# Path of the sparse per-node accumulators through DRAM: block stores in rank order and a gather by rank on the way back

A Trainium2 kernel in raw Bass, reviewed for correctness before it was run.

## The reference

~~~python
import numpy as np
import jax
import jax.numpy as jnp
def _softmax(x, axis=-1):
    return jax.nn.softmax(x, axis=axis)
def _gelu(x):
    return jax.nn.gelu(x, approximate=True)
def _silu(x):
    return jax.nn.silu(x)
def _sigmoid(x):
    return jax.nn.sigmoid(x)
def _layernorm(x, axis=-1, eps=1e-05):
    m = jnp.mean(x, axis=axis, keepdims=True)
    v = jnp.var(x, axis=axis, keepdims=True)
    return (x - m) / jnp.sqrt(v + eps)
def _scatter_add(tgt, idx, src, axis=0):
    return tgt.at[idx].add(src)
def _segment_sum(src, seg, n):
    return jax.ops.segment_sum(src, seg, n)
kernel_name = 'mk_gnn_preln_d1_gnn_r8_3820fc'
def setup_inputs(seed: int=0):
    np.random.seed(seed)
    _w = jnp.asarray
    def _rec_inputs():
        import jax
        import jax.numpy as jnp
        _gk = jax.random.key(seed)
        x = -0.0005121 + 1.001 * jax.random.normal(jax.random.fold_in(_gk, 1), (6250, 64), jnp.float32)
        _s = jax.random.randint(jax.random.fold_in(_gk, 2), (100000,), 0, 6250, jnp.int32)
        _d = jax.random.randint(jax.random.fold_in(_gk, 3), (100000,), 0, 6250, jnp.int32)
        _loop = jnp.arange(6250, dtype=jnp.int32)
        src = jnp.concatenate([_s, _d, _loop])
        dst = jnp.concatenate([_d, _s, _loop])
        _o = jnp.argsort(dst, stable=True)
        src = src[_o]
        dst = dst[_o]
        edge_attr_4 = -0.0005303 + 1.00001 * jax.random.normal(jax.random.fold_in(_gk, 12), (206250, 4), jnp.float32)
        return (x, src, dst, edge_attr_4)
    x, src, dst, edge_attr_4 = _rec_inputs()
    def _L0_gnn_setup():
        import jax, jax.numpy as jnp
        import numpy as np
        import math
        N_NODES = 6250
        N_EDGES = 62500
        HIDDEN = 64
        N_LAYERS = 4
        DELTA = 2.5
        N_AGG = 6
        N_SCALE = 3
        EPS_BN = 1e-05
        def _batchnorm(x, gamma, beta):
            mu = jnp.mean(x, axis=0)
            var = jnp.mean(jnp.square(x - mu), axis=0)
            return (x - mu) * jax.lax.rsqrt(var + EPS_BN) * gamma + beta
        def _pna_layer(h, src, dst, WM, bM, WU, bU, g_t, b_t, Wmix, bmix, g_o, b_o):
            n = h.shape[0]
            msg = jnp.concatenate([h[src], h[dst]], axis=1) @ WM + bM
            deg = jax.ops.segment_sum(jnp.ones(src.shape[0], h.dtype), dst, num_segments=n)
            denom = jnp.maximum(deg, 1.0)[:, None]
            s = jax.ops.segment_sum(msg, dst, num_segments=n)
            mean = s / denom
            mean_sq = jax.ops.segment_sum(msg * msg, dst, num_segments=n) / denom
            var = jax.nn.relu(mean_sq - mean * mean)
            std = jnp.sqrt(var + 1e-30)
            has = (deg > 0)[:, None]
            mx = jnp.where(has, jax.ops.segment_max(msg, dst, num_segments=n), 0.0)
            mn = jnp.where(has, jax.ops.segment_min(msg, dst, num_segments=n), 0.0)
            agg = jnp.concatenate([mean, mx, mn, std, var, s], axis=1)
            logD = jnp.log(deg + 1.0)[:, None]
            amp = logD / DELTA
            att = jnp.where(logD > 0, DELTA / jnp.where(logD > 0, logD, 1.0), 0.0)
            h_neigh = jnp.concatenate([agg, agg * amp, agg * att], axis=1)
            hu = jnp.concatenate([h, h_neigh], axis=1) @ WU + bU
            hu = hu * (1.0 / math.sqrt(n))
            hbn = _batchnorm(hu, g_t, b_t)
            hm = jax.nn.leaky_relu(hbn @ Wmix + bmix, 0.01)
            out = hm + h
            return jax.nn.relu(_batchnorm(out, g_o, b_o)) + h
        key = jax.random.key(seed)
        ks = jax.random.split(key, 12)
        d = HIDDEN
        L = N_LAYERS
        din_u = (N_AGG * N_SCALE + 1) * d
        return {'node_feat': jax.random.normal(ks[0], (N_NODES, d), jnp.float32), 'edge_feat': jax.random.normal(ks[1], (N_EDGES, 4), jnp.float32), 'edge_src': jax.random.randint(ks[2], (N_EDGES,), 0, N_NODES, jnp.int32), 'edge_dst': jax.random.randint(ks[3], (N_EDGES,), 0, N_NODES, jnp.int32), 'WM': jax.random.normal(ks[4], (L, 2 * d, d), jnp.float32) / math.sqrt(2 * d), 'bM': jnp.zeros((L, d), jnp.float32), 'WU': jax.random.normal(ks[5], (L, din_u, d), jnp.float32) / math.sqrt(din_u), 'bU': jnp.zeros((L, d), jnp.float32), 'gamma_t': jnp.ones((L, d), jnp.float32), 'beta_t': jnp.zeros((L, d), jnp.float32), 'Wmix': jax.random.normal(ks[6], (L, d, d), jnp.float32) / math.sqrt(d), 'bmix': jnp.zeros((L, d), jnp.float32), 'gamma_o': jnp.ones((L, d), jnp.float32), 'beta_o': jnp.zeros((L, d), jnp.float32)}
    _L0_gnn_all = _L0_gnn_setup()
    _L0_gnn_in = {k: v for k, v in _L0_gnn_all.items() if k in ('WM', 'bM', 'WU', 'bU', 'gamma_t', 'beta_t', 'Wmix', 'bmix', 'gamma_o', 'beta_o')}
    del _L0_gnn_all
    return {'x': x, 'src': src, 'dst': dst, 'edge_attr_4': edge_attr_4, 'L0_gnn_WM': _L0_gnn_in['WM'], 'L0_gnn_bM': _L0_gnn_in['bM'], 'L0_gnn_WU': _L0_gnn_in['WU'], 'L0_gnn_bU': _L0_gnn_in['bU'], 'L0_gnn_gamma_t': _L0_gnn_in['gamma_t'], 'L0_gnn_beta_t': _L0_gnn_in['beta_t'], 'L0_gnn_Wmix': _L0_gnn_in['Wmix'], 'L0_gnn_bmix': _L0_gnn_in['bmix'], 'L0_gnn_gamma_o': _L0_gnn_in['gamma_o'], 'L0_gnn_beta_o': _L0_gnn_in['beta_o']}
def reference(x, src, dst, edge_attr_4, L0_gnn_WM, L0_gnn_bM, L0_gnn_WU, L0_gnn_bU, L0_gnn_gamma_t, L0_gnn_beta_t, L0_gnn_Wmix, L0_gnn_bmix, L0_gnn_gamma_o, L0_gnn_beta_o):
    import jax
    import jax.numpy as jnp
    def _L0_gnn_ref(node_feat, edge_feat, edge_src, edge_dst, WM, bM, WU, bU, gamma_t, beta_t, Wmix, bmix, gamma_o, beta_o):
        import jax, jax.numpy as jnp
        import numpy as np
        import math
        N_NODES = 6250
        N_EDGES = 62500
        HIDDEN = 64
        N_LAYERS = 4
        DELTA = 2.5
        N_AGG = 6
        N_SCALE = 3
        EPS_BN = 1e-05
        def _batchnorm(x, gamma, beta):
            mu = jnp.mean(x, axis=0)
            var = jnp.mean(jnp.square(x - mu), axis=0)
            return (x - mu) * jax.lax.rsqrt(var + EPS_BN) * gamma + beta
        def _pna_layer(h, src, dst, WM, bM, WU, bU, g_t, b_t, Wmix, bmix, g_o, b_o):
            n = h.shape[0]
            msg = jnp.concatenate([h[src], h[dst]], axis=1) @ WM + bM
            deg = jax.ops.segment_sum(jnp.ones(src.shape[0], h.dtype), dst, num_segments=n)
            denom = jnp.maximum(deg, 1.0)[:, None]
            s = jax.ops.segment_sum(msg, dst, num_segments=n)
            mean = s / denom
            mean_sq = jax.ops.segment_sum(msg * msg, dst, num_segments=n) / denom
            var = jax.nn.relu(mean_sq - mean * mean)
            std = jnp.sqrt(var + 1e-30)
            has = (deg > 0)[:, None]
            mx = jnp.where(has, jax.ops.segment_max(msg, dst, num_segments=n), 0.0)
            mn = jnp.where(has, jax.ops.segment_min(msg, dst, num_segments=n), 0.0)
            agg = jnp.concatenate([mean, mx, mn, std, var, s], axis=1)
            logD = jnp.log(deg + 1.0)[:, None]
            amp = logD / DELTA
            att = jnp.where(logD > 0, DELTA / jnp.where(logD > 0, logD, 1.0), 0.0)
            h_neigh = jnp.concatenate([agg, agg * amp, agg * att], axis=1)
            hu = jnp.concatenate([h, h_neigh], axis=1) @ WU + bU
            hu = hu * (1.0 / math.sqrt(n))
            hbn = _batchnorm(hu, g_t, b_t)
            hm = jax.nn.leaky_relu(hbn @ Wmix + bmix, 0.01)
            out = hm + h
            return jax.nn.relu(_batchnorm(out, g_o, b_o)) + h
        del edge_feat
        h = node_feat
        for i in range(N_LAYERS):
            h = _pna_layer(h, edge_src, edge_dst, WM[i], bM[i], WU[i], bU[i], gamma_t[i], beta_t[i], Wmix[i], bmix[i], gamma_o[i], beta_o[i])
        return h
    h = jnp.maximum(_layernorm(x, axis=-1), 0.0)
    x = x + _L0_gnn_ref(h, edge_attr_4, src, dst, L0_gnn_WM, L0_gnn_bM, L0_gnn_WU, L0_gnn_bU, L0_gnn_gamma_t, L0_gnn_beta_t, L0_gnn_Wmix, L0_gnn_bmix, L0_gnn_gamma_o, L0_gnn_beta_o)
    return x
_drawn_inputs = setup_inputs
def setup_inputs(seed=0):
    import zlib
    import numpy as np
    out = dict(_drawn_inputs(seed))
    spreads = {'L0_gnn_bM': (0.0, 0.453),
     'L0_gnn_bU': (0.0, 0.8),
     'L0_gnn_gamma_t': (1.0, 0.2),
     'L0_gnn_beta_t': (0.0, 0.362),
     'L0_gnn_bmix': (0.0, 0.317),
     'L0_gnn_gamma_o': (1.0, 0.2),
     'L0_gnn_beta_o': (0.0, 0.1)}
    factors = {}
    for name, (base, spread) in spreads.items():
        noise = np.random.default_rng([zlib.crc32(name.encode()), seed]).standard_normal(out[name].shape)
        drawn = base * np.exp(spread * noise) if base else spread * noise
        out[name] = jnp.asarray(drawn.astype(out[name].dtype))
    for name, factor in factors.items():
        out[name] = (out[name] * factor).astype(out[name].dtype)
    return out
~~~

## The kernel before

This version passed the check below.

Parts that the change does not touch are left out, as marked.

~~~python
import math
from contextlib import ExitStack
import concourse.bass as bass
from concourse import mybir
F32, I32, I16, BF16 = mybir.dt.float32, mybir.dt.int32, mybir.dt.int16, mybir.dt.bfloat16
ALU = mybir.AluOpType
ACT = mybir.ActivationFunctionType
AX = mybir.AxisListType
ds = bass.ds
P = 128
N = 6250
E = 206250
D = 64
LAYERS = 4
AGGS = 6
DELTA = 2.5
EPS = 1e-5
HUGE = 3.0e38
NP = 125
TILES = 50
HALF = 25
FC = HALF * NP
BATCH = 4
BATCHES = -(-HALF // BATCH)
WIDE = BATCH * NP
STEPS = [slice(m * WIDE, min((m + 1) * WIDE, FC)) for m in range(BATCHES)]
BLOCK = 550
BLOCKS = E // BLOCK
SEARCHES = TILES + 1
PICKED = [0, 6, 17, 34, SEARCHES]
FOUND_FIRST = 40
ROUND = 64
WIN_STEP, WIN = 16, ROUND + 16
WINDOWS = E // WIN_STEP + 1
WIN_DIRECT = (E - WIN) // WIN_STEP + 1
TAIL0 = WIN_DIRECT * WIN_STEP
TAIL_REAL = E - TAIL0
TAIL = (WINDOWS - WIN_DIRECT - 1) * WIN_STEP + WIN
LIST = TILES * ROUND
CH = 482
NCH = 13
QP = CH * NCH
BLOCK_W = 9 * D // 2
RING = 5
STREAM, GROUPS = 5, TILES // RING
BLOCK_BITS = -(1 << 23) + 0xFF80
GB = RING * CH
EBLK = 3
VROWS = TILES // 2
SEL = 64 + VROWS - 1
RT = TILES
TT = RT + 1
DUMMY = RT
ACCW = 4 * D
def planned():
# ... lines 56 to 63 left out
    plan = []
    for t in range(RT):
        c = 0
        while c < ROUND:
# ... lines 68 to 73 left out
PLAN = planned()
ROUNDS = PLAN[0]
WIDTH = [sum(c > r for c in PLAN) for r in range(ROUNDS)]
FIRST = [sum(WIDTH[:r]) for r in range(ROUNDS + 1)]
STATIC = FIRST[ROUNDS]
GC, RING_G = 3, 5
BY_ROUND = [(r, t, min(GC, WIDTH[r] - t)) for r in range(ROUNDS) for t in range(0, WIDTH[r], GC)]
SPREAD = [(k + 0.5) / len(part) for part in ([g for g in BY_ROUND if g[2] > 1], [g for g in BY_ROUND if g[2] == 1])
          for k in range(len(part))]
COL_GROUPS = [g for _, g in sorted(zip(SPREAD, sorted(BY_ROUND, key=lambda g: g[2] == 1)))]
LEAD = [g for g in COL_GROUPS if g[1] >= HALF][:14]
COL_GROUPS = LEAD + [g for g in COL_GROUPS if g not in LEAD]
SLOT_COLS = [sum(w for _, _, w in COL_GROUPS[b::RING_G]) for b in range(RING_G)]
COL_SPAN = (56, 580)
AHEAD = 12
LAST_GROUP = [max((g for g, (_, t0, w) in enumerate(COL_GROUPS) if t0 <= t < t0 + w), default=-1) for t in range(RT)]
REST = RT * ROUND
BINS = ROUND + 4
COUNTING = P
BIG_TILES = -(-(E // (ROUND + 1)) // P)
BIG_GROUP = 4
BT = BINS * TILES
SCAN_CHUNKS = 8
SCAN = BT // SCAN_CHUNKS
PAY = D + 4
W_BB, W_U0, W_MIX, W_BM, W_U, W_COL = 0, 128, 256, 384, 448, 1024
W_ALL = W_COL + 6
C_BMIX, C_GT, C_BT, C_GO, C_BO, C_BU = (W_COL + i for i in range(6))
PAIRS = [(1, 2), (0, 5), (3, 4)]
M_GROUPS = [(0, 4, 8), (4, 10, 24), (10, 16, 32), (16, 23, 40), (23, HALF, TILES)]
REST_LOADS = 6 + 6 + 12 + 1
# ... lines 105 to 111 left out
ORDER = [s for m in range(BATCHES) for s in blocks_of(m)]
BATCH_AT = [m for m in range(BATCHES) for _ in blocks_of(m)]
def build(nc, x, src, dst, WM, bM, WU, bU, gamma_t, beta_t, Wmix, bmix, gamma_o, beta_o, out):
    assert E == BLOCKS * BLOCK and BLOCKS <= 512 and N == NP * TILES
    assert BT == SCAN * SCAN_CHUNKS and SCAN <= 512 and QP >= N
    windows = nc.dram_tensor("windows", (WINDOWS, WIN), I32).ap()
    pos_d = nc.dram_tensor("pos_d", (RT * P, PAY), I32).ap()
    table = nc.dram_tensor("table", (N, 2 * D), F32).ap()
    left = nc.dram_tensor("left", (RT * P, ACCW), F32).ap()
    ohd = nc.dram_tensor("ohd", (NCH * GROUPS, NP + 1, GB), BF16).ap()
    vd = nc.dram_tensor("vd", (TILES, QP), BF16).ap()
    dense_d = nc.dram_tensor("dense_d", (2, P, QP), F32).ap()
    table3 = table.rearrange("(p i) f -> p i f", i=TILES)
    left3 = left[0:N, :].rearrange("(p i) f -> p i f", i=TILES)
    x3 = x.rearrange("(p i) f -> p i f", i=TILES)
    out3 = out.rearrange("(p i) f -> p i f", i=TILES)
    with ExitStack() as ctx:
        def sb(name, shape, dt=F32):
            return ctx.enter_context(nc.sbuf_tensor(name, shape, dt))
        def sem(name):
            return ctx.enter_context(nc.semaphore(name))
        accL = sb("accL", [P, TT * ACCW])
        split = sb("split", [P, TILES, 3, 3 * D], BF16)
        RE = sb("RE", [P, (STREAM + 2) * GB // 2])
        scr = sb("scr", [P, 3136])
        hT = sb("hT", [P, FC])
        rows = sb("rows", [P, 16, 2 * D])
        lists = sb("lists", [P, RT * PAY], I32)
        CNT = sb("CNT", [P, RT])
        W = sb("W", [P, W_ALL])
        WAB = sb("WAB", [P, LAYERS, P])
        ident = sb("ident", [P, P])
        fold = sb("fold", [P, P])
        HD = sb("HD", [P, TILES, 2])
        AA = sb("AA", [P, TILES, 2])
        RDEN = sb("RDEN", [P, TILES])
        nid = sb("nid", [P, RT], I32)
        DEGr = sb("DEGr", [P, RT])
        first_r = sb("first_r", [P, RT])
        idx = sb("idx", [P, 1], I32)
        blank_row = sb("blank_row", [1, 3 * 2 * D], BF16)
# ... lines 153 to 163 left out
        bank = [ctx.enter_context(nc.psum_tensor(f"bank{i}", [P, 512], F32)) for i in range(8)]
        G, SB = [bank[2 + i] for i in range(RING)], bank[7]
        TPS, UPS, BPS = [bank[0], bank[1]], [bank[4], bank[5]], bank[6]
        HPS = [UPS[k][:, 6 * D:6 * D + NP] for k in range(2)]
        FPS = [bank[k][:, 0:3 * NP] for k in (2, 3, 7)]
# ... lines 169 to 172 left out
        BK = [back[:, b * GB:(b + 1) * GB] for b in range(STREAM)]
        VB = [back[:, b * GB:(b + 1) * GB] for b in range(STREAM, STREAM + 2)]
# ... lines 175 to 177 left out
        HUT = scr[:, 0:FC]
        T = accL[:, 0:TILES * 2 * D].rearrange("p (a j f) -> p a j f", a=2, j=HALF)
        acc3 = accL[:, :].rearrange("p (t f) -> p t f", f=ACCW)
        OT = accL[:, 6500:6500 + FC]
        Z = accL[:, 9700:9700 + FC]
        spl = split[:, :, :, :].rearrange("p (a j) k w -> p a j k w", a=2)
        rest_r = aggb[:, 0:BATCH * 2 * P]
        ring = rows[:, 0:RING_G * GC, :]
        flat_split = split[:, :, :, :].rearrange("p s k w -> p (s k w)").bitcast(F32)
        MT, ST = (flat_split[:, k * BLOCK_W * HALF:k * BLOCK_W * HALF + 2 * FC] for k in range(2))
# ... lines 188 to 194 left out
        SQ = flat_rows[:, 750:1006].rearrange("p (a f) -> p a f", a=2)
        mq = [flat_rows[:, 1006 + 256 * k:1262 + 256 * k].rearrange("p (a f) -> p a f", a=2) for k in range(2)]
        hu = [flat_rows[:, 1518 + 128 * k:1646 + 128 * k] for k in range(2)]
        BS = flat_rows[:, 1774:1902].rearrange("p (a f) -> p a f", a=2)
# ... lines 199 to 202 left out
        XF = flat_split[:, 0:LIST].rearrange("p (a j f) -> p a j f", a=2, j=HALF)
        OUTB = flat_split[:, LIST:2 * LIST].rearrange("p (a j f) -> p a j f", a=2, j=HALF)
# ... lines 205 to 218 left out
        LEN = small(TILES)
# ... lines 220 to 229 left out
        SELW = small((SEL + P + 1) // 2).bitcast(BF16)
# ... lines 231 to 250 left out
        WINB = accL[:, w0:w0 + TILES * WIN].rearrange("p (t w) -> p t w", w=WIN).bitcast(I32)
        KA, KB = accL[:, 0:LIST], accL[:, LIST:2 * LIST]
        tmpA, tmpB = accL[:, 2 * LIST:3 * LIST], accL[:, 3 * LIST:4 * LIST]
        XN = flat_split[:, 0:LIST].rearrange("p (t f) -> p t f", f=D)
# ... lines 255 to 257 left out
        KF = flat_split[:, 2 * LIST:3 * LIST]
        code = flat_split[:, 0:LIST // 2].bitcast(BF16)
        half_w = (FC + 1) // 2
        EB = [RE[:, k * half_w:(k + 1) * half_w].bitcast(BF16) for k in range(EBLK)]
        VI = flat_split[:, LIST:LIST + FC].bitcast(I32)
        scale_v = row_i[:, 0:1].bitcast(F32)
        codeT, V = (RE[:, k * half_w:(k + 1) * half_w].bitcast(BF16) for k in (EBLK, EBLK + 1))
        PAYB = accL[:, 9600:9600 + TILES * PAY].bitcast(I32).rearrange("p (t f) -> p t f", f=PAY)
# ... lines 266 to 290 left out
        S = {n: sem(n) for n in names}
        blk_s = [sem(f"found{i}") for i in range(7)]
        col_g = blk_s[0:RING_G]
        SEARCHED = [16 * len(range(b, SEARCHES, 7)) for b in range(RING_G)]
# ... lines 295 to 314 left out
        BIG_STEPS = 17
        @block.sync
        def _(sp):
            with nc.allow_non_contiguous_dma(reason="one sample of each block"):
                sp.dma_start(samples_i[0:1, :], bass.AP(dst.tensor, 0, [[E, 1], [BLOCK, BLOCKS]])).then_inc(S["ld_smp"], 16)
            sp.wait_ge(S["dve_c"], 1)
            for a in range(2):
# ... lines 322 to 324 left out
            sp.dma_start(tail_i[0:1, 0:TAIL_REAL], src[TAIL0:E].rearrange("(p f) -> p f", p=1)).then_inc(S["tail_ld"], 16)
            sp.dma_start(windows[0:even, :], bass.AP(src.tensor, 0, [[WIN_STEP, even], [1, WIN]])).then_inc(S["win_st"], 16)
            sp.dma_start(windows[even:WIN_DIRECT, :],
                         bass.AP(src.tensor, even * WIN_STEP, [[WIN_STEP, WIN_DIRECT - even], [1, WIN]])).then_inc(S["win_st"], 16)
            sp.wait_ge(S["tail_ld"], 16)
            for i in range(WINDOWS - WIN_DIRECT):
# ... lines 331 to 418 left out
        def _(act):
# ... lines 420 to 434 left out
            act.wait_ge(S["a"], 2)
            nc.scalar.activation(key[:, :], c2[:, 0:TILES], ACT.Sqrt, bias=epsc, scale=1.0 / D).then_inc(S["a"], 1)
            act.wait_ge(S["h0_done"], 2)
            for t in range(TILES):
# ... lines 439 to 458 left out
            with act.Fori(0, LAYERS) as l:
# ... lines 460 to 611 left out
                for r in STEPS[0:3]:
                    nc.scalar.activation(OT[:, r], OT[:, r], ACT.Relu, bias=c_bias, scale=c_scale).then_inc(S["r_done"], 1)
        @block.gpsimd
        def _(pool):
            nc.gpsimd.iota(ndi[:, :], pattern=[[1, SEARCHES]], base=0, channel_multiplier=TILES).then_inc(S["pool_c"], 1)
            nc.gpsimd.iota(binsi[:, :], pattern=[[1, COUNTING]], base=0, channel_multiplier=0).then_inc(S["pool_c"], 1)
            pool.wait_ge(S["dve_c"], 1)
            nc.gpsimd.affine_select(out=ident[:, :], in_=onesf[:, 0:P], compare_op=ALU.is_equal, fill=0.0, base=0,
                                    pattern=[[-1, P]], channel_multiplier=1).then_inc(S["pool_c"], 1)
            nc.gpsimd.iota(row_i[:, 0:1], pattern=[[0, 1]], base=0, channel_multiplier=1).then_inc(S["pool_c"], 1)
            nc.gpsimd.affine_select(out=below_f[:, :], in_=onesf[:, 0:P], compare_op=ALU.is_ge, fill=0.0, base=0,
                                    pattern=[[-1, P]], channel_multiplier=1).then_inc(S["pool_c"], 1)
            for i in range(SEARCHES):
                if i in PICKED:
                    pool.wait_ge(S["c1_done"], PICKED.index(i) + 1)
                if i >= 7:
                    pool.wait_ge(S["c2_done"], i - 6)
                nc.gpsimd.indirect_dma_start(found[:, i % 7, :], None, dst.rearrange("(n b) -> n b", b=BLOCK),
                                             bass.IndirectOffsetOnAxis(ap=blki[:, i:i + 1], axis=0)).then_inc(blk_s[i % 7], 16)
            pool.wait_ge(S["win_ready"], 1)
            pool.wait_ge(S["win_st"], 16 * (2 + WINDOWS - WIN_DIRECT))
            for t in range(TILES):
                if t == FOUND_FIRST:
                    pool.wait_ge(S["win_ready"], 2)
                nc.gpsimd.indirect_dma_start(WINB[:, t, :], None, windows,
                                             bass.IndirectOffsetOnAxis(ap=win_i[:, t:t + 1], axis=0)).then_inc(win_g[t // 10], 16)
            pool.wait_ge(S["rank_done"], 1)
            pool.wait_ge(S["paid"], 1)
            for i in range(TILES):
                nc.gpsimd.indirect_dma_start(pos_d, bass.IndirectOffsetOnAxis(ap=rank_i[:, i:i + 1], axis=0),
                                             PAYB[:, i, :], None).then_inc(S["sc_pos"], 16)
            pool.wait_ge(S["sc_pos"], 16 * TILES)
            nc.gpsimd.dma_start(lists[:, :], pos_d.rearrange("(p t) f -> p (t f)", t=RT)).then_inc(S["pos_ld"], 16)
            pool.wait_ge(S["turns_done"], 1)
            more = pool.value_load(extra[0:1, 0:1], min_val=0, max_val=E // ROUND)
            rest = pool.value_load(turns[0:1, 0:1], min_val=0, max_val=REST)
            with pool.Fori(0, LAYERS) as l:
# ... lines 649 to 651 left out
                    ins.then_inc(S["cleared"], 1)
                    wait(pool, "cleared", l * 3 + cleared[0])
                wait(pool, "split_done", finished(l, 1))
                late = acc3[:, HALF:TT, :]
                cleared_by(nc.gpsimd.memset(late[:, :, 0:2 * D], 0.0))
                cleared_by(nc.gpsimd.memset(late[:, :, 2 * D:3 * D], -HUGE))
                cleared_by(nc.gpsimd.memset(late[:, :, 3 * D:4 * D], HUGE))
                pool.wait_ge(S["pos_ld"], 16)
                wait(pool, "tab_st", (l + 1) * (32 * BATCHES))
                NG = len(COL_GROUPS)
                first, last = COL_SPAN
                fetched = 0
                def scatter(t, signal):
                    nc.gpsimd.indirect_dma_start(left, bass.IndirectOffsetOnAxis(ap=lists[:, t * PAY + D:t * PAY + D + 1], axis=0),
                                                 acc3[:, t, :], None).then_inc(S[signal], 16)
                to_scatter = sorted(range(RT), key=lambda t: LAST_GROUP[t])
                for g, (r, t, w) in enumerate(COL_GROUPS):
                    b = g % RING_G
                    fetched += w
                    wait(pool, "joined", l * NG + g + 1)
                    wait(pool, "g_ready", l * (NCH * TILES) + first + fetched * (last - first) // STATIC - AHEAD)
                    for k in range(w):
                        c = (t + k) * PAY + r
                        nc.gpsimd.indirect_dma_start(ring[:, b * GC + k, :], None, table,
                                                     bass.IndirectOffsetOnAxis(ap=lists[:, c:c + 1], axis=0)).then_inc(col_g[b], 16)
                    done = [t for t in to_scatter if LAST_GROUP[t] + RING_G <= g][:1]
                    for t in done:
                        if t < HALF:
                            wait(pool, "acc_ready", l * 3 + 3)
                        scatter(t, "lf_sc")
                        to_scatter.remove(t)
                wait(pool, "joined", (l + 1) * NG + RING_G)
                for t in to_scatter:
                    scatter(t, "lf_sc")
                with pool.If(rest > 0):
                    with pool.Fori(0, rest) as i:
                        wait(pool, "idx_ready", l * rest + i + RT + 1)
                        nc.gpsimd.indirect_dma_start(rows[:, 0, :], None, table,
                                                     bass.IndirectOffsetOnAxis(ap=idx[:, 0:1], axis=0)).then_inc(S["gathered"], 16)
                    wait(pool, "added", (l + 1) * rest + RT + 1)
                    for t in range(RT):
                        scatter(t, "lf_rest")
                    wait(pool, "lf_rest", (l + 1) * (16 * RT))
                with pool.If(more > 0):
                    with pool.Fori(0, more) as k:
                        with pool.Fori(0, BIG_TILES) as t:
                            n = (l * more + k) * BIG_TILES + t
                            wait(pool, "big_ready", n + 1)
                            nc.gpsimd.indirect_dma_start(big[0], None, windows,
                                                         bass.IndirectOffsetOnAxis(ap=big_win, axis=0)).then_inc(S["big_found"], 16)
                            with pool.Fori(0, ROUND // BIG_GROUP) as q:
                                wait(pool, "big_next", n * (ROUND // BIG_GROUP) + q + 1)
                                for c in range(BIG_GROUP):
                                    nc.gpsimd.indirect_dma_start(rows[:, c, :], None, table,
                                                                 bass.IndirectOffsetOnAxis(ap=big_idx[:, c:c + 1], axis=0)).then_inc(S["big_rows"], 16)
                            wait(pool, "big_added", (n + 1) * ROUND + 1)
                            nc.gpsimd.inc_swdge_sem([S["big_found"], S["big_rows"]], [16, 16 * ROUND], mode="sub")
                            pool.sem_inc(S["big_reset"])
                    for t in range(RT):
                        scatter(t, "lf_more")
                    wait(pool, "lf_more", (l + 1) * (16 * RT))
                wait(pool, "lf_sc", (l + 1) * (16 * RT))
                for g in range(5):
                    for a in range(2):
                        nc.gpsimd.dma_start(Lv[0:NP, a, 5 * g:5 * g + 5, :],
                                            left3[:, a * HALF + 5 * g:a * HALF + 5 * g + 5, :]).then_inc(l_ld[g], 16)
        @block.vector
        def _(dve):
            step = chained(dve, "v")
            bcast = lambda v, shape: v.to_broadcast(shape)
            L3 = [P, TILES, ROUND]
            def as3(v):
                return v.rearrange("p (t j) -> p t j", j=ROUND)
            nc.vector.memset(onesf[:, :], 1.0)
            nc.vector.memset(ones_bf[:, :], 1.0)
            nc.vector.memset(tail_i[0:1, :], 0)
            nc.vector.memset(oneh, 1.0)
            nc.vector.memset(W[:, :], 0.0)
# ... lines 730 to 747 left out
            def pick_blocks(g):
                dve.wait_ge(S["c1_ps"], PICKED[g + 1])
                r = slice(PICKED[g], PICKED[g + 1])
                step(nc.vector.tensor_scalar(c1[:, r], c1[:, r], 0.5, 0.5 * BLOCKS - 1.0, ALU.mult, ALU.add))
                step(nc.vector.tensor_scalar(c1[:, r], c1[:, r], 0.0, None, ALU.max))
                nc.vector.tensor_copy(blki[:, r], c1[:, r]).then_inc(S["c1_done"], 1)
            pick_blocks(0)
            for w in sorted(set(WIDTH)):
                nc.vector.memset(first_f[0:1, ROUND - ROUNDS + WIDTH[::-1].index(w):ROUND - WIDTH.index(w)], float(w))
            if ROUNDS < ROUND:
# ... lines 758 to 788 left out
            nc.vector.nop().then_inc(S["big_added"], 1)
            nc.vector.nop().then_inc(S["gathered"], 16 * RT)
            nc.vector.nop().then_inc(S["idx_ready"], RT)
            nc.vector.nop().then_inc(S["added"], RT + 1)
            nc.vector.nop().then_inc(S["tops"], 1)
            nc.vector.nop().then_inc(S["joined"], RING_G)
            nc.vector.nop().then_inc(S["s_evac"], 1)
            nc.vector.nop().then_inc(S["w_free"], 1)
# ... lines 797 to 822 left out
            for k in range(4):
                nc.vector.tensor_scalar(offb[:, k, :], start_i[:, :], 8 >> k, None, ALU.bitwise_and)
            nc.vector.tensor_reduce(LT2[:, :], deg[:, :], AX.X, ALU.max).then_inc(S["big_mx"], 1)
            dve.wait_ge(S["ld_x"], 32)
            mean = c1[:, 0:TILES]
# ... lines 828 to 845 left out
            for g in range(5):
# ... lines 847 to 854 left out
                if g == 1:
                    dve.wait_ge(S["a"], 3)
                    step(nc.vector.reciprocal(key[:, :], key[:, :]))
                    nc.vector.tensor_tensor(mean, mean, key[:, :], ALU.mult).then_inc(S["h0_done"], 1)
            half_up = 12582912.0
            def rounded(o):
# ... lines 861 to 911 left out
            def of_block():
# ... lines 913 to 918 left out
                nc.vector.tensor_scalar(EB[k % EBLK][:, 0:2 * half_w], codeT[:, 0:2 * half_w], 2.0 ** (s - 61), 2.0 ** (s - 62),
                                        ALU.min, ALU.max).then_inc(S["e_ready"], 1)
                made[0] += 1
            stage = [0]
# ... lines 923 to 949 left out
            for m, r in enumerate(STEPS):
                dve.wait_ge(S["v_int"], m + 1)
                nc.vector.tensor_scalar(VI[:, r], VI[:, r], P - 1, None, ALU.bitwise_and).then_inc(S["v_low"], 1)
            nc.vector.tensor_scalar(key[:, :], cnt[:, :], -1.0, float(ROUND + 1), ALU.mult, ALU.add)
            step(nc.vector.tensor_scalar(own[:, :], deg[:, :], float(ROUND), None, ALU.is_le))
            nc.vector.tensor_scalar(c1[:, 0:TILES], nd[:, 0:TILES], float(N), float(ROUND + 2), ALU.is_ge, ALU.mult)
            step(nc.vector.tensor_tensor(key[:, :], key[:, :], own[:, :], ALU.mult))
            step(nc.vector.tensor_tensor(key[:, :], key[:, :], c1[:, 0:TILES], ALU.max))
            hot = onehot.rearrange("p (c i) -> p c i", i=TILES)
            nc.vector.tensor_tensor(hot, bcast(key.unsqueeze(1), [P, BINS, TILES]),
                                    bcast(binsf[:, 0:BINS].unsqueeze(2), [P, BINS, TILES]), ALU.is_equal).then_inc(S["hot_done"], 1)
            for k in range(SCAN_CHUNKS):
# ... lines 962 to 968 left out
            rounded(tops_f[0:1, :])
            step(nc.vector.tensor_tensor(tops_f[0:1, :], tops_f[0:1, :], first_f[0:1, :], ALU.max))
            step(nc.vector.tensor_tensor(extra_f[0:1, :], tops_f[0:1, :], first_f[0:1, :], ALU.subtract))
            step(nc.vector.tensor_tensor_scan(upto_f[0:1, :], onesf[0:1, 0:ROUND], extra_f[0:1, :], 0.0, ALU.mult, ALU.add))
            nc.vector.tensor_copy(tops_of[0:1, :], tops_f[0:1, :])
            nc.vector.tensor_copy(extra_of[0:1, :], extra_f[0:1, :])
            step(nc.vector.tensor_tensor(tops_f[0:1, :], upto_f[0:1, :], tops_f[0:1, :], ALU.subtract))
            nc.vector.tensor_scalar(number_of[0:1, :], tops_f[0:1, :], float(RT), None, ALU.add)
            nc.vector.tensor_copy(turns[0:1, :], upto_f[0:1, ROUND - 1:ROUND]).then_inc(S["turns_done"], 1)
            for k in range(SCAN_CHUNKS):
# ... lines 979 to 981 left out
            step(nc.vector.tensor_tensor(before, before, onehot, ALU.mult))
            step(nc.vector.tensor_reduce(c2[:, 0:TILES], before.rearrange("p (c i) -> p i c", i=TILES), AX.X, ALU.add))
            step(nc.vector.tensor_copy(rank_i[:, :], c2[:, 0:TILES]))
            nc.vector.tensor_scalar(start_i[:, :], rank_i[:, :], P.bit_length() - 1, None, ALU.arith_shift_right)
            step(nc.vector.tensor_scalar(win_i[:, :], rank_i[:, :], P - 1, None, ALU.bitwise_and))
            nc.vector.scalar_tensor_tensor(rank_i[:, :], win_i[:, :], float(RT), start_i[:, :], ALU.mult, ALU.add).then_inc(S["rank_done"], 1)
            dve.wait_ge(S["turns_done"], 1)
            more = dve.value_load(extra[0:1, 0:1], min_val=0, max_val=E // ROUND)
            rest = dve.value_load(turns[0:1, 0:1], min_val=0, max_val=REST)
            dve.wait_ge(S["paid"], 1)
            nc.vector.nop().then_inc(S["t_ps"], 1)
            def further_rounds(l):
                wait(dve, "lf_sc", (l + 1) * (16 * RT))
                nc.vector.memset(kb, float(ROUND)).then_inc(S["kb_done"], 1)
                wait(dve, "kb_done", (l * (more + 1)) + 1)
                with dve.Fori(0, more) as k:
                    with dve.Fori(0, BIG_TILES) as t:
                        n = (l * more + k) * BIG_TILES + t
                        count = [0]
                        def step(ins):
                            count[0] += 1
                            ins.then_inc(S["big_v"], 1)
                            wait(dve, "big_v", n * BIG_STEPS + count[0])
                        deg_t = DEGr[:, ds(t, 1)]
                        step(nc.vector.tensor_scalar(big_start, deg_t, -1.0, 0.0, ALU.add, ALU.max))
                        step(nc.vector.tensor_scalar(big_start, big_start, kb, None, ALU.min))
                        step(nc.vector.tensor_tensor(big_start, big_start, first_r[:, ds(t, 1)], ALU.add))
# ... lines 1009 to 1027 left out
                        with dve.Fori(0, ROUND // BIG_GROUP) as q:
# ... lines 1029 to 1031 left out
                            for c in range(BIG_GROUP):
# ... lines 1033 to 1035 left out
                                nc.vector.scalar_tensor_tensor(accL[:, ds(o, 2 * D)], row, big_keep[:, ds(q * BIG_GROUP + c, 1)],
                                                               accL[:, ds(o, 2 * D)], ALU.mult, ALU.add)
                                nc.vector.tensor_tensor(accL[:, ds(o + 2 * D, D)], accL[:, ds(o + 2 * D, D)], row[:, 0:D], ALU.max)
                                nc.vector.tensor_tensor(accL[:, ds(o + 3 * D, D)], accL[:, ds(o + 3 * D, D)], row[:, 0:D],
                                                        ALU.min).then_inc(S["big_added"], 1)
# ... lines 1041 to 1045 left out
            STEPS_ALL = 3 * (BATCHES + 1) + 12 + 4 * HALF
# ... lines 1047 to 1052 left out
            def dense_part(l, numbers, chunks):
# ... lines 1054 to 1074 left out
                def greatest(n, k, first=False):
# ... lines 1076 to 1079 left out
                    else:
                        nc.vector.tensor_tensor(accM[k % 2], accM[k % 2], G[k % RING][:, 0:CH], ALU.max).then_inc(S["g_used"], 1)
                def close_chunk(c):
                    wait(dve, "g_used", (l * NCH + c + 1) * TILES + RING)
                    wait(dve, "st_m", (l * NCH + c) * 16 + 16)
                    nc.vector.tensor_tensor(stM, accM[0], accM[1], ALU.max).then_inc(S["m_staged"], 1)
                def compare(g):
                    b = g % STREAM
                    dve.wait_ge(vb_ld[g % 2], 16 * (g // 2 + 1))
                    if g >= STREAM:
                        dve.wait_ge(S["dense_done"], g - STREAM + 2)
                        dve.wait_ge(oh_st[b], 16 * (g // STREAM))
                    nc.vector.tensor_scalar(BK[b][0:NP + 1, :], VB[g % 2][0:NP + 1, :], answers[0:NP + 1, :], None,
                                            ALU.is_equal).then_inc(S["cmp"], 1)
                def columns_past_the_plan():
                    wait(dve, "joined", (l + 1) * NG + RING_G)
                    wait(dve, "lf_sc", (l + 1) * (16 * RT))
                    with dve.Fori(0, ROUND) as q:
                        extras, start, top, number = (
                            dve.value_load(v[0:1, ds(q, 1)], min_val=0, max_val=most)
                            for v, most in ((extra_of, RT), (first_of, RT), (tops_of, RT), (number_of, REST + RT)))
                        with dve.If(extras > 0):
                            with dve.Fori(start, top) as t:
                                n = l * rest + number + t
                                wait(dve, "added", n + 1)
                                nc.vector.tensor_tensor(kb, CNT[:, ds(t, 1)], bins64[:, ds((ROUND - 1) - q, 1)], ALU.is_gt)
                                nc.vector.tensor_copy(idx[:, 0:1], lists[:, ds(t * PAY + (ROUND - 1) - q, 1)]).then_inc(S["idx_ready"], 1)
                                wait(dve, "gathered", n * 16 + 16)
                                wait(dve, "idx_ready", n + 1)
                                row, o = rows[:, 0, :], t * ACCW
                                nc.vector.tensor_tensor(accL[:, ds(o + 2 * D, D)], accL[:, ds(o + 2 * D, D)], row[:, 0:D], ALU.max)
                                nc.vector.tensor_tensor(accL[:, ds(o + 3 * D, D)], accL[:, ds(o + 3 * D, D)], row[:, 0:D], ALU.min)
                                nc.vector.scalar_tensor_tensor(accL[:, ds(o, 2 * D)], row, kb, accL[:, ds(o, 2 * D)], ALU.mult,
                                                               ALU.add).then_inc(S["added"], 1)
                NG = len(COL_GROUPS)
                def column_group(g, part):
                    r, t, w = COL_GROUPS[g]
                    b = g % RING_G
                    got = ring[:, b * GC:b * GC + w, :]
                    acc = acc3[:, t:t + w, :]
                    n = l * NG + g
                    if part == 0:
                        wait_at(dve, col_g[b], l * (16 * SLOT_COLS[b]) + SEARCHED[b] + 16 * sum(w for _, _, w in COL_GROUPS[b:g + 1:RING_G]))
                        wait_at(dve, "tops", n + 1)
                        nc.vector.tensor_tensor(acc[:, :, 2 * D:3 * D], acc[:, :, 2 * D:3 * D], got[:, :, 0:D], ALU.max)
                        nc.vector.tensor_tensor(acc[:, :, 3 * D:4 * D], acc[:, :, 3 * D:4 * D], got[:, :, 0:D], ALU.min).then_inc(S["tops"], 1)
                    elif part == 1:
# ... lines 1127 to 1129 left out
                    else:
                        wait_at(dve, "masked", n + 1)
                        wait_at(dve, "joined", n + RING_G)
                        nc.vector.tensor_tensor(acc[:, :, 0:2 * D], acc[:, :, 0:2 * D], got, ALU.add).then_inc(S["joined"], 1)
                def columns_at(first, last):
                    done, due = 0, {}
                    for g, (_, _, w) in enumerate(COL_GROUPS):
                        done += w
                        k = first + done * (last - first) // STATIC
                        for part in range(3):
                            due.setdefault(k + part, []).append((g, part))
                    return due
                def dense(n0, span):
                    due = columns_at(*span)
                    opened = min(k for k in due for g, _ in due[k] if g >= len(LEAD))
                    if 0 in chunks:
                        n_step[0] = 0
# ... lines 1147 to 1150 left out
                    for c in chunks:
                        if c:
                            wait(dve, "m_staged", l * NCH + c)
                        for k in range(TILES):
                            at = c * TILES + k
                            if c == 0 and (k == 0 or BATCH_AT[k] != BATCH_AT[k - 1]) and BATCH_AT[k] + 1 < BATCHES:
                                parts(BATCH_AT[k] + 1)
                            if at == span[0] and numbers:
                                dve.wait_ge(S["pos_ld"], 16)
                                for o, v in ((1, first_r), (2, DEGr), (3, CNT)):
                                    nc.vector.tensor_copy(v[:, :], lists[:, :].rearrange("p (t f) -> p f t", f=PAY)[:, D + o, :]).then_inc(S["listed"], 1)
                                dve.wait_ge(S["listed"], 3)
                            if at == span[0]:
# ... lines 1164 to 1166 left out
                            greatest(n0 + c * TILES, k, k < 2)
                            if numbers and at % RING == 1 and at // RING + 2 < NCH * GROUPS:
                                compare(at // RING + 2)
                            for g, part in due.get(at, []):
# ... lines 1171 to 1178 left out
            def node_part(l):
# ... lines 1180 to 1205 left out
                def gather_up(j, earlier=None):
                    def between(part):
                        if earlier is not None:
                            scale(earlier, part)
                    i = l * HALF + j
                    q = j % 2
                    g = agg[q][0:NP]
                    lj = Lv[0:NP, :, j, :]
                    tp = TPS[q][0:NP, :].rearrange("p (s a f) -> p s a f", s=2, a=2)
                    bp = BPS[0:NP, 0:P].rearrange("p (a f) -> p a f", a=2)
                    hd = HD[:, :, :].rearrange("p (a j) k -> p a j k", a=2)[0:NP, :, j, :]
                    rd = RDEN[:, :].rearrange("p (a j) -> p a j", a=2)[0:NP, :, j]
                    if j % 5 == 0:
                        wait(dve, l_ld[j // 5], l * 32 + 32)
                    wait(dve, "t_ps", i + 2)
                    if j >= 1:
                        wait(dve, "agg_v", i)
                    if j >= 2:
                        wait(dve, "at_ps", 2 * (i - 1))
                    sqv_, bs, td = SQ[0:NP], BS[0:NP], tBD[0:NP]
                    b4 = [NP, 2, 2, D]
                    begun(nc.vector.tensor_tensor(sqv_, tp[:, 1], lj[:, :, 0:2 * D], ALU.add))
                    nc.vector.tensor_tensor(g[:, :, 0, :], tp[:, 0, :, D:2 * D], lj[:, :, 2 * D:3 * D], ALU.max)
                    between(0)
                    settled()
                    nc.vector.tensor_tensor(mq[q][0:NP], sqv_, bcast(rd.unsqueeze(2), [NP, 2, 2 * D]), ALU.mult).then_inc(S["mq_ready"], 1)
# ... lines 1232 to 1274 left out
                WS = bigbuf[:, 0:P]
# ... lines 1276 to 1278 left out
                for m in range(BATCHES + 1):
                    if m < BATCHES:
                        r = STEPS[m]
                        wait(dve, "z_done", l * BATCHES + m + 1)
                        nc.vector.scalar_tensor_tensor(Z[:, r], Z[:, r], 0.01, Z[:, r], ALU.mult, ALU.max).then_inc(S["leaky"], 1)
                    if m == 0:
                        continue
# ... lines 1286 to 1293 left out
                for m in range(BATCHES):
# ... lines 1295 to 1301 left out
                    else:
                        wait(dve, "normed", l * (BATCHES - 3) + m - 2)
                        nc.vector.scalar_tensor_tensor(hT[:, r], OT[:, r], 0.0, hT[:, r], ALU.max, ALU.add).then_inc(S["h_next"], 1)
                assert n_step[0] == STEPS_ALL, n_step[0]
            dense_part(0, True, range(NCH))
# ... lines 1307 to 1499 left out
_INS = ["x", "src", "dst", "WM", "bM", "WU", "bU", "gamma_t", "beta_t", "Wmix", "bmix", "gamma_o", "beta_o"]
def kernel(**inputs):
# ... lines 1502 to 1506 left out
    for name in _INS:
        a = np.ascontiguousarray(inputs[name if name in ("x", "src", "dst") else "L0_gnn_" + name])
        arrays[f"in_{name}"] = a
        args.append(nc.dram_tensor(f"in_{name}", a.shape, mybir.dt.from_np(a.dtype), kind="ExternalInput").ap())
    out = nc.dram_tensor("out_x", (N, D), F32, kind="ExternalOutput").ap()
# ... lines 1512 to 1515 left out
~~~

## The change

The accumulators in `accL` are kept in rank order, while the node phase needs them in node order. Instead of scattering each of the 50 rank tiles to its node's row of `left`, the change stores `left` in rank order with five plain ten-tile block stores, each issued once its tiles have received their last column group. The reordering moves to the load: 50 indirect gathers fetch each node's row into `Lv` through `rank_i`. This takes the indirect scatters out of the gpsimd queue while the column gathers run.

~~~diff
--- before.py
+++ after.py
@@ -86,8 +86,10 @@
 SLOT_COLS = [sum(w for _, _, w in COL_GROUPS[b::RING_G]) for b in range(RING_G)]
 COL_SPAN = (56, 580)
 AHEAD = 12
 LAST_GROUP = [max((g for g, (_, t0, w) in enumerate(COL_GROUPS) if t0 <= t < t0 + w), default=-1) for t in range(RT)]
+SHARES = [(40, 50), (30, 40), (20, 30), (10, 20), (0, 10)]
+SHARE_DONE = [max(LAST_GROUP[t0:t1]) for t0, t1 in SHARES]
 REST = RT * ROUND
 BINS = ROUND + 4
 COUNTING = P
 BIG_TILES = -(-(E // (ROUND + 1)) // P)
@@ -121,9 +123,9 @@
     ohd = nc.dram_tensor("ohd", (NCH * GROUPS, NP + 1, GB), BF16).ap()
     vd = nc.dram_tensor("vd", (TILES, QP), BF16).ap()
     dense_d = nc.dram_tensor("dense_d", (2, P, QP), F32).ap()
     table3 = table.rearrange("(p i) f -> p i f", i=TILES)
-    left3 = left[0:N, :].rearrange("(p i) f -> p i f", i=TILES)
+    left3 = left.rearrange("(p t) f -> p t f", t=RT)
     x3 = x.rearrange("(p i) f -> p i f", i=TILES)
     out3 = out.rearrange("(p i) f -> p i f", i=TILES)
     with ExitStack() as ctx:
         def sb(name, shape, dt=F32):
@@ -660,12 +662,12 @@
                 wait(pool, "tab_st", (l + 1) * (32 * BATCHES))
                 NG = len(COL_GROUPS)
                 first, last = COL_SPAN
                 fetched = 0
-                def scatter(t, signal):
-                    nc.gpsimd.indirect_dma_start(left, bass.IndirectOffsetOnAxis(ap=lists[:, t * PAY + D:t * PAY + D + 1], axis=0),
-                                                 acc3[:, t, :], None).then_inc(S[signal], 16)
-                to_scatter = sorted(range(RT), key=lambda t: LAST_GROUP[t])
+                def write(share, signal):
+                    t0, t1 = SHARES[share]
+                    nc.gpsimd.dma_start(left3[:, t0:t1, :], acc3[:, t0:t1, :]).then_inc(S[signal], 16)
+                written = 0
                 for g, (r, t, w) in enumerate(COL_GROUPS):
                     b = g % RING_G
                     fetched += w
                     wait(pool, "joined", l * NG + g + 1)
@@ -673,26 +675,25 @@
                     for k in range(w):
                         c = (t + k) * PAY + r
                         nc.gpsimd.indirect_dma_start(ring[:, b * GC + k, :], None, table,
                                                      bass.IndirectOffsetOnAxis(ap=lists[:, c:c + 1], axis=0)).then_inc(col_g[b], 16)
-                    done = [t for t in to_scatter if LAST_GROUP[t] + RING_G <= g][:1]
-                    for t in done:
-                        if t < HALF:
+                    if written < len(SHARES) and SHARE_DONE[written] + RING_G <= g:
+                        if SHARES[written][0] < HALF:
                             wait(pool, "acc_ready", l * 3 + 3)
-                        scatter(t, "lf_sc")
-                        to_scatter.remove(t)
+                        write(written, "lf_sc")
+                        written += 1
                 wait(pool, "joined", (l + 1) * NG + RING_G)
-                for t in to_scatter:
-                    scatter(t, "lf_sc")
+                for share in range(written, len(SHARES)):
+                    write(share, "lf_sc")
                 with pool.If(rest > 0):
                     with pool.Fori(0, rest) as i:
                         wait(pool, "idx_ready", l * rest + i + RT + 1)
                         nc.gpsimd.indirect_dma_start(rows[:, 0, :], None, table,
                                                      bass.IndirectOffsetOnAxis(ap=idx[:, 0:1], axis=0)).then_inc(S["gathered"], 16)
                     wait(pool, "added", (l + 1) * rest + RT + 1)
-                    for t in range(RT):
-                        scatter(t, "lf_rest")
-                    wait(pool, "lf_rest", (l + 1) * (16 * RT))
+                    for share in range(len(SHARES)):
+                        write(share, "lf_rest")
+                    wait(pool, "lf_rest", (l + 1) * (16 * len(SHARES)))
                 with pool.If(more > 0):
                     with pool.Fori(0, more) as k:
                         with pool.Fori(0, BIG_TILES) as t:
                             n = (l * more + k) * BIG_TILES + t
@@ -706,16 +707,17 @@
                                                                  bass.IndirectOffsetOnAxis(ap=big_idx[:, c:c + 1], axis=0)).then_inc(S["big_rows"], 16)
                             wait(pool, "big_added", (n + 1) * ROUND + 1)
                             nc.gpsimd.inc_swdge_sem([S["big_found"], S["big_rows"]], [16, 16 * ROUND], mode="sub")
                             pool.sem_inc(S["big_reset"])
-                    for t in range(RT):
-                        scatter(t, "lf_more")
-                    wait(pool, "lf_more", (l + 1) * (16 * RT))
-                wait(pool, "lf_sc", (l + 1) * (16 * RT))
-                for g in range(5):
+                    for share in range(len(SHARES)):
+                        write(share, "lf_more")
+                    wait(pool, "lf_more", (l + 1) * (16 * len(SHARES)))
+                wait(pool, "lf_sc", (l + 1) * (16 * len(SHARES)))
+                for j in range(HALF):
                     for a in range(2):
-                        nc.gpsimd.dma_start(Lv[0:NP, a, 5 * g:5 * g + 5, :],
-                                            left3[:, a * HALF + 5 * g:a * HALF + 5 * g + 5, :]).then_inc(l_ld[g], 16)
+                        i = a * HALF + j
+                        nc.gpsimd.indirect_dma_start(Lv[:, a, j, :], None, left,
+                                                     bass.IndirectOffsetOnAxis(ap=rank_i[:, i:i + 1], axis=0)).then_inc(l_ld[j // 5], 16)
         @block.vector
         def _(dve):
             step = chained(dve, "v")
             bcast = lambda v, shape: v.to_broadcast(shape)
@@ -990,9 +992,9 @@
             rest = dve.value_load(turns[0:1, 0:1], min_val=0, max_val=REST)
             dve.wait_ge(S["paid"], 1)
             nc.vector.nop().then_inc(S["t_ps"], 1)
             def further_rounds(l):
-                wait(dve, "lf_sc", (l + 1) * (16 * RT))
+                wait(dve, "lf_sc", (l + 1) * (16 * len(SHARES)))
                 nc.vector.memset(kb, float(ROUND)).then_inc(S["kb_done"], 1)
                 wait(dve, "kb_done", (l * (more + 1)) + 1)
                 with dve.Fori(0, more) as k:
                     with dve.Fori(0, BIG_TILES) as t:
@@ -1092,9 +1094,9 @@
                     nc.vector.tensor_scalar(BK[b][0:NP + 1, :], VB[g % 2][0:NP + 1, :], answers[0:NP + 1, :], None,
                                             ALU.is_equal).then_inc(S["cmp"], 1)
                 def columns_past_the_plan():
                     wait(dve, "joined", (l + 1) * NG + RING_G)
-                    wait(dve, "lf_sc", (l + 1) * (16 * RT))
+                    wait(dve, "lf_sc", (l + 1) * (16 * len(SHARES)))
                     with dve.Fori(0, ROUND) as q:
                         extras, start, top, number = (
                             dve.value_load(v[0:1, ds(q, 1)], min_val=0, max_val=most)
                             for v, most in ((extra_of, RT), (first_of, RT), (tops_of, RT), (number_of, REST + RT)))
@@ -1215,9 +1217,9 @@
                     bp = BPS[0:NP, 0:P].rearrange("p (a f) -> p a f", a=2)
                     hd = HD[:, :, :].rearrange("p (a j) k -> p a j k", a=2)[0:NP, :, j, :]
                     rd = RDEN[:, :].rearrange("p (a j) -> p a j", a=2)[0:NP, :, j]
                     if j % 5 == 0:
-                        wait(dve, l_ld[j // 5], l * 32 + 32)
+                        wait(dve, l_ld[j // 5], l * 160 + 160)
                     wait(dve, "t_ps", i + 2)
                     if j >= 1:
                         wait(dve, "agg_v", i)
                     if j >= 2:
~~~

## The check

The check is the build for the chip, then a run in the instruction-level simulator with its race detector on. The run must end, and the outputs must be finite and agree with the reference within bounds. The ways it can end:

A. it passes
B. a data race: two accesses to the same memory (SBUF, PSUM or DRAM) that nothing orders, a PSUM bank conflict among them
C. a semaphore race: a wait that different increments can meet, or an increment or clear that is not ordered with a wait and can change what the wait sees
D. deadlock or hang: instructions wait on each other for ever, whether the build finds the cycle, the simulator stops, or the run times out
E. NaN or inf turns up in an output or on the way
F. wrong values: finite, but they differ from the reference by more than the check allows
G. a read of memory that was never written or still holds another tile's data, or an access out of bounds
H. the build refuses the kernel: no space, an operand or instruction that the hardware rules do not allow, or a check of the builder such as low-precision accumulation
I. the chip stops the program with an error

## The review, before the run

**Index mapping.** `rank_i` ends as `win_i * RT + start_i`, which is (rank & 127)·50 + (rank >> 7). `lists` is loaded from `pos_d` as `"(p t) f -> p (t f)"`, so the node with `rank_i` = p·50+t lives in `acc3[p, t]`. The new `left3` uses `"(p t) f -> p t f", t=RT`, so that accumulator is row p·50+t of `left`. The gather for `i = a * HALF + j` reads `left[rank_i[:, i]]`, and partition q, column i is node q·50+i, as in the old `left3`. The two agree.

**Bounds and initialisation.** `left` has 6400 rows. The shares 40-50, 30-40, 20-30, 10-20 and 0-10 cover all 50 tiles on 128 partitions, so every row is written. The old setup scatter already needed `rank_i` to be a permutation of 0..6399, the padding partitions 125-127 included, to fill `pos_d`.

**Store guard.** `joined` starts at RING_G = 5. The wait for `l * NG + g + 1` therefore proves that groups 0..g-5 are finished. `SHARE_DONE[written] + RING_G <= g` takes the maximum of `LAST_GROUP` over the share, so groups that straddle a share boundary count on both sides. A finish order that is not monotonic only delays a store. Shares left over follow the wait for all groups.

**Cleared memory.** Tiles 25 and up are cleared by gpsimd itself and awaited through `cleared`. The test `SHARES[written][0] < HALF` catches share (20, 30), which spans both halves, so `acc_ready` is awaited there. Stores at the end rely on `joined`, as the old remainder did.

**Counts.** `lf_sc` gains 5·16 = 80 per layer. The gpsimd wait and both visible vector waits use `16 * len(SHARES)`. `lf_rest` and `lf_more` match too. Each `l_ld` gets 5 j × 2 halves × 16 = 160 per layer, and the vector wait is `l * 160 + 160`. These are totals over all outstanding transfers, and the Trainium skill's DMA page says that one queue does not order completions.

**Reuse of `left`.** The gathers come after `wait(pool, "lf_sc", ...)`. The next layer's stores come after that layer's `joined`, which the vector engine raises only after waiting on all five `l_ld`. The `rest` path rewrites `left` after `added`, which follows the vector engine's own `lf_sc` wait.

**Reuse of `Lv`.** `Lv`'s definition is not shown; by size it appears to overlay `accL`. Its writes wait for the stores that read `accL`. The gathers now also write partitions 125-127, which the old loads skipped. Those writes are covered by the same `l_ld` totals, awaited at j = 0, 5, 10, 15 and 20, before the node phase writes `Z` and `OT`.

**Shapes.** `Lv[:, a, j, :]` is 128×256 against a 128×1 offset, the form already used for `WINB` and `ring`. The store is [128, 10, 256] on both sides.

**Numerics.** The same fp32 bytes travel by another route. No arithmetic changes.

**Least trusted place.** `rank_i` used to be needed only during setup and is now read in all four layers, but its declaration is neither shown nor changed. If it lay in an overlaid area such as `scr` (which becomes `HUT`) or `rows`, later gathers would read overwritten indices. With `HUT`, the node phase needs only `l_ld[0]` to start, so gathers for later j would race with its writes. Nothing visible writes `rank_i` after `rank_done`, and the whole edit depends on its survival, so persistent storage is the likelier case, though no visible line proves it. A second gap would be an unshown wait still expecting `16 * RT` on `lf_sc` or 32 on `l_ld`. The visible waiters were all updated.

Chances: A 0.62, B 0.13, C 0.02, D 0.05, E 0.01, F 0.06, G 0.08, H 0.02, I 0.01.

Forecast: A

## The result

The version passed the check. It also gave the right result on a Trainium2 chip.

## Which parts matter

Each of these was run through the same check:

- the change without its part at lines 1096 to 1219 (from `wait(dve, "lf_sc", (l + 1) * (16 * RT))`) of the kernel before: failed with a semaphore race ("SemaphoreRace: DVE (I-11117) waits for semaphore $243 left_loaded0 >= 32, which can be met by Pool (I-5663) (incremented it to 16), Pool (I-5666) (incremented it to 32) and also by Pool (I-5687) (incremented it to 144), Pool (I-5690) (incremented it to 160): on hardware the wait may pass after either.")

## Why

The change reverses the indirection. The old code scattered each tile's rows to their nodes' places in `left` and loaded plainly. The new code stores plainly and gathers by `rank_i`. The places below could break it.

**The row mapping.** `rank_i` is `win_i * RT + start_i`, that is (rank & 127)·50 + (rank >> 7). `lists` is loaded with `"(p t) f -> p (t f)"`, so the accumulator of that node lies in `acc3[p, t]` with row p·50+t. `left.rearrange("(p t) f -> p t f", t=RT)` stores it in the same row, and the gather for `i = a * HALF + j` reads it by `rank_i[:, i:i + 1]`. Had the old slice `left[0:N, :]` stayed, the view would have had 125 partitions against 128 in `acc3`, with no place for accumulators on partitions 125 to 127 (not run).

**The `l_ld` counts.** Each of the five semaphores now gets 5 values of j × 2 halves × 16 = 160 per layer, and the vector engine waits for `l * 160 + 160`. The run without the part at lines 1096 to 1219 decides this place. The old wait for 32 could be met after the gathers that brought the count "to 16" and "to 32", but also by those that brought it "to 144" and "to 160". It therefore did not show which gathers had landed. Only the full total does.

**The `lf_sc` counts.** Five stores give 80 per layer, and the waits use `16 * len(SHARES)`. An old wait for 16·50 = 800 in `columns_past_the_plan` would have no way to be met in layer 0. In code order the gpsimd engine issues its 80 before `pool.If(rest > 0)` and then waits for `idx_ready`, which the vector engine raises past its starting `RT` only after its own `lf_sc` wait. That is a hang if the path is taken. This was not run alone: the run with the part left out restored both old waits and failed on `left_loaded0`.

**The early stores.** `joined` starts at `RING_G` = 5, so `wait(pool, "joined", l * NG + g + 1)` proves groups 0 to g-5 done. A share goes out when `SHARE_DONE[written] + RING_G <= g`, with `SHARE_DONE` the maximum over its ten tiles. Taking one tile's last group in place of the maximum could store a tile while the vector engine still adds to it (not run).

**Reuse across layers.** The gathers follow `wait(pool, "lf_sc", (l + 1) * (16 * len(SHARES)))`. The next layer's stores follow that layer's `joined`, raised by the vector engine after it has awaited all five `l_ld`.

**The life of `rank_i`.** It is now read in all four layers. The pass with the race detector on, and the right result on the chip, show that its contents survive that long on the path taken.

The evidence does not show these inputs entering the `rest > 0` or `more > 0` branches, so the `lf_rest` and `lf_more` counts rest on reading alone. No run isolates the store guard, the `acc_ready` wait or any of the three `lf_sc` waits.

## On a chip

The Trainium skill's DMA page ("DMA: Bandwidth & Descriptors") says that DMAs on one queue need not complete in order and that partial semaphore counts do not tell which data landed, so a wait short of the full total can let stale data through on a chip, though a right run does not prove that there is no such wait. The chip run gave the right result here, which speaks for the branches those inputs took in that run. Whether `rest` or `more` was above zero on the chip is not shown.

## The review in hindsight

The forecast was right. The deciding step was the count: "Each `l_ld` gets 5 j × 2 halves × 16 = 160 per layer, and the vector wait is `l * 160 + 160`", together with the remark that these are totals over all outstanding transfers. The run with that part left out names four of those increments, the last to 160, and the race that a wait for 32 makes.

The doubt over `rank_i` was the proper one to keep open, since its new lifetime of four layers was a real change in what the kernel asks of that buffer. The passing run closed it for the path taken.

One place was thinner than the rest: `lf_rest` and `lf_more` were said to "match too" by their counts, without asking what keeps a later addition to `accL` from overtaking those stores. The visible code answers for `lf_rest`: gpsimd waits for it before it issues the `big_rows` gathers that feed the further additions.

## What to carry to other kernels

When one DMA is split into many on the same semaphore, recount the increments per trip and change every wait to the full new total. The old smaller number can still be reached, but by several different transfers, and the detector reports that as a semaphore race. When an indirection moves from the store to the load, follow one row through both views, and check that the index buffer stays intact until its new last reader.
